# A change to a kernel

A Trainium2 kernel in raw Bass. Each change is traced through the code before it is run; then its result is given, and at the end why.

## The inputs

From the reference program:

~~~python
kernel_name = 'mk_adj_preln_d1_adj_r2_b8da49'
_drawn_inputs = setup_inputs
def setup_inputs(seed: int=0):
    np.random.seed(seed)
    _w = jnp.asarray
    def _rec_inputs():
        import jax
        import jax.numpy as jnp
        _gk = jax.random.key(seed)
        x = 7.22e-05 + 1 * jax.random.normal(jax.random.fold_in(_gk, 1), (32, 256, 1024), jnp.float32)
        _w = (1.0 + jnp.arange(256, dtype=jnp.float32)) ** (-0.5)
        _w = _w / _w.mean()
        _pij = jnp.clip(0.0078125 * _w[:, None] * _w[None, :], 0.0, 1.0)
        _a = jax.random.uniform(jax.random.fold_in(_gk, 2), (256, 256)) < _pij
        _a = jnp.logical_or(_a, jnp.swapaxes(_a, -1, -2))
        _a = jnp.logical_or(_a, jnp.eye(256, dtype=bool))
        _af = _a.astype(jnp.float32)
        _af = _af * jax.random.uniform(jax.random.fold_in(_gk, 3), (256, 256), jnp.float32, 0.05, 0.0885215)
        adj = _af
        return (x, adj)
    x, adj = _rec_inputs()
    def _L0_gnn_setup():
        import jax, jax.numpy as jnp
        import numpy as np
        B, S, N = (8, 256, 1024)
        HID = 256
        K = 8
        def _construct_adj(x, k):
            Bn, Sn, Nn = x.shape
            fv = x.mean(axis=1)
            nf = fv / jnp.linalg.norm(fv, axis=1, keepdims=True)
            sim = nf[:, :, None] * nf[:, None, :]
            kk = min(k, Nn - 1)
            _, idx = jax.lax.top_k(sim, kk + 1)
            idx = idx[..., 1:]
            b_ix = jnp.arange(Bn)[:, None, None]
            r_ix = jnp.arange(Nn)[None, :, None]
            adj = jnp.zeros((Bn, Nn, Nn), x.dtype).at[b_ix, r_ix, idx].set(1.0)
            adj = jnp.maximum(adj, jnp.swapaxes(adj, 1, 2))
            d = jnp.arange(Nn)
            adj = adj.at[:, d, d].set(1.0)
            return adj
        def _gc(x, adj, W, b):
            deg = adj.sum(axis=2, keepdims=True)
            deg = jnp.where(deg == 0, jnp.ones_like(deg), deg)
            h = x @ W.T + b
            return jnp.einsum('bij,bjh->bih', adj / deg, h)
        key = jax.random.key(seed)
        k0, k1, k2 = jax.random.split(key, 3)
        x = jax.random.normal(k0, (B, S, N), jnp.float32)
        W1 = jax.random.normal(k1, (HID, S), jnp.float32) * 0.02
        b1 = jnp.zeros((HID,), jnp.float32)
        W2 = jax.random.normal(k2, (S, HID), jnp.float32) * 0.02
        b2 = jnp.zeros((S,), jnp.float32)
        return {'x': x, 'W1': W1, 'b1': b1, 'W2': W2, 'b2': b2}
    _L0_gnn_all = _L0_gnn_setup()
    _L0_gnn_in = {k: v for k, v in _L0_gnn_all.items() if k in ('b1', 'b2')}
    del _L0_gnn_all
    return {'x': x, 'adj': adj, 'L0_gnn_b1': _L0_gnn_in['b1'], 'L0_gnn_b2': _L0_gnn_in['b2']}
def setup_inputs(seed=0):
    import zlib
    import numpy as np
    out = dict(_drawn_inputs(seed))
    spreads = {'L0_gnn_b1': (0.0, 0.555), 'L0_gnn_b2': (0.0, 0.1)}
    factors = {}
    for name, (base, spread) in spreads.items():
        noise = np.random.default_rng([zlib.crc32(name.encode()), seed]).standard_normal(out[name].shape)
        drawn = base * np.exp(spread * noise) if base else spread * noise
        out[name] = jnp.asarray(drawn.astype(out[name].dtype))
    for name, factor in factors.items():
        out[name] = (out[name] * factor).astype(out[name].dtype)
    return out
~~~

## The kernel

This version passes the check below. Parts that the changes do not touch are left out, as marked.

~~~python
import concourse.bass as bass
from concourse import mybir
from concourse.alu_op_type import AluOpType as ALU
from contextlib import ExitStack
ACT = mybir.ActivationFunctionType
AX = mybir.AxisListType
F32 = mybir.dt.float32
F16 = mybir.dt.float16
BF16 = mybir.dt.bfloat16
U32 = mybir.dt.uint32
B, S, N = 32, 256, 1024
P = 128
KC = S // P
HALF = 512
NH = N // HALF
TOPK = 8
NC = 8
NU = TOPK
U0 = 1
DEG = float(TOPK + 1)
EPS = 1e-5
BIG = 2.0 ** 100
PAD = 8
TK = 9
LANES = 32
PARTS = 3
GB = P // LANES
SIZES = (4,) * 8
NG = len(SIZES)
FIRST = [sum(SIZES[:g]) for g in range(NG)]
GROUP = [g for g in range(NG) for _ in range(SIZES[g])]
LANE = [n - FIRST[GROUP[n]] for n in range(B)]
NX, NHL, NHF = 12, 10, 3
RB = 8
RG = 3
HMAX = 32.0
TINY = 2.0 ** -40
ROOM = 2.0 ** 14
CLASS_WANT = (1, -2, 0, -3)
UMARK = 16.0
def node_class_constants():
# ... lines 42 to 65 left out
    base[:, 32:64] = np.tile(const, GB)
# ... lines 67 to 69 left out
C_BASE = C_PICK + 64
C_ISU = C_BASE + 96
C_MINE = C_ISU + GB
C_ALL = C_MINE + GB
def gnn_kernel(nc, x, adj_t, bias1, bias1_row, bias2_row, consts, out):
    x_v = x.rearrange("b (k p) n -> b p k n", p=P)
    out_v = out.rearrange("b (k p) n -> b p k n", p=P)
    with ExitStack() as ctx:
        def sb(name, shape, dt=F32):
            return ctx.enter_context(nc.sbuf_tensor(name, shape, dt))
        def sem(name):
            return ctx.enter_context(nc.semaphore(name))
# ... lines 82 to 144 left out
        ps = [ctx.enter_context(nc.psum_tensor(f"ps{i}", [P, KC, HALF], F32)) for i in range(3)]
        pf = ctx.enter_context(nc.psum_tensor("pf", [P, HALF], F32))
        pm = ctx.enter_context(nc.psum_tensor("pm", [P, HALF], F32))
# ... lines 148 to 151 left out
        def scal(i):
            return sc[:, i:i + 1]
# ... lines 154 to 179 left out
        n_ready = sem("n_ready")
        nd_ready = sem("nd_ready")
        rdeg_ready = sem("rdeg_ready")
        gathered = sem("gathered")
# ... lines 184 to 188 left out
        wq1_ready = sem("wq1_ready")
        v1_ready = sem("v1_ready")
        row_ps = sem("row_ps")
        row_x = sem("row_x")
        row_a = sem("row_a")
        row_t = sem("row_t")
# ... lines 195 to 205 left out
        l1_ps = sem("l1_ps")
        hi2_ready = sem("hi2_ready")
        lo2_ready = sem("lo2_ready")
        l2_ps = sem("l2_ps")
        done = sem("done")
        def batches(g):
            return range(FIRST[g], FIRST[g] + SIZES[g])
        def is_group(g):
            return 0 <= g < NG
        def is_batch(n):
            return 0 <= n < B
        def ends(g):
            if g < 0:
                return 0
            return FIRST[g] + SIZES[g] if g < NG else B
        def front(g, q):
            if g + 1 >= NG:
                return None
            n = max(ends(g + 1) - 1, 0) + q
            stop = max(ends(g + 2) - 1, 0) if g + 2 < NG else B
            return n if n < stop else None
        def unit(g, i):
            of = NH * SIZES[g]
            layer, u = (1, i) if i < of else (2, i - of)
            return layer, FIRST[g] + u // NH, u % NH
        def units(g, q):
            return [unit(g, i) for i in range(q * SIZES[g], (q + 1) * SIZES[g])] if is_group(g) else []
        def place(layer, n, half):
            g = GROUP[n]
            return 2 * NH * FIRST[g] + (layer - 1) * NH * SIZES[g] + NH * LANE[n] + half
        def unit_of_place(i):
            g = max(k for k in range(NG) if 2 * NH * FIRST[k] <= i)
            return unit(g, i - 2 * NH * FIRST[g])
        def hold(dve, s, value, column):
            dve.wait_ge(s, value)
            dve.memset(spare[:, column:column + 1], 0.0)
        block = ctx.enter_context(nc.Block())
        @block.sync
        def _(sp):
            def load(n):
                for k in range(KC):
                    sp.dma_start(xs[:, n % NX, k], x_v[n, :, k]).then_inc(x_in[n % NX][k], 16)
            load(0)
            for dst, src in ((wt[:], adj_t.rearrange("(k p) o -> p k o", p=P)), (cs[:], consts),
                             (b1[:], bias1), (b1r[:], bias1_row.to_broadcast([P, S])),
                             (b2r[:], bias2_row.to_broadcast([P, S]))):
                sp.dma_start(dst, src).then_inc(loaded, 16)
            for n in range(1, NX):
                load(n)
            for n in range(B):
                sp.wait_ge(done, NH * (n + 1))
                sp.dma_start(out_v[n], xs[:, n % NX]).then_inc(stored[n % NX], 16)
                if n >= 1 and n - 1 + NX < B:
                    sp.wait_ge(stored[(n - 1) % NX], 16 * ((n - 1) // NX + 1))
                    load(n - 1 + NX)
            for n in range(B - NX, B):
                sp.wait_ge(stored[n % NX], 16 * (n // NX + 1))
        @block.tensor
        def _(pe):
            pe.wait_ge(const_ready, 5)
            pe.wait_ge(wabs, 1)
            for k in range(KC):
                last = pe.matmul(pm_r, ones[:], wa[:, k], start=(k == 0), stop=(k == KC - 1))
            last.then_inc(wsum, 1)
            def main(layer, n, half):
                slot, cols = n % NHL, slice(half * HALF, (half + 1) * HALF)
                i = place(layer, n, half)
                if i >= 3:
                    was, m, h = unit_of_place(i - 3)
                    pe.wait_ge(lo2_ready if was == 1 else done, NH * m + h + 1)
                if layer == 1:
                    pe.wait_ge(lo_ready, KC * (n + 1))
                else:
                    pe.wait_ge(lo2_ready, NH * n + half + 1)
                    if half == 0:
                        pe.wait_ge(yu_put, n + 1)
                if i == 0:
                    pe.wait_ge(w_ready, 1)
                for m in range(KC):
                    o = slice(m * P, (m + 1) * P)
                    for k in range(KC):
                        for w, part in ((wh, 0), (wh, 1), (wl, 0)):
                            pe.matmul(ps[i % 3][:, m], w[:, k, o], hl[:, slot, part, k, cols],
                                      start=(k == 0 and w is wh and part == 0), stop=False)
            def rows(layer, n, half):
                g, cols = GROUP[n], slice(half * HALF, (half + 1) * HALF)
                i = place(layer, n, half)
                if half == 0:
                    pe.wait_ge(l1w_ready if layer == 1 else l2w_ready, GB * g + LANE[n] + 1)
                if half == 0 and n == FIRST[g]:
                    pe.wait_ge(onehot_ready, g + 1)
                w = (l1w if layer == 1 else l2w)[:, LANE[n]]
                for m in range(KC):
                    last = pe.matmul(ps[i % 3][:, m], w[:, m * P:(m + 1) * P], onehot[:, g % 2, cols],
                                     start=False, stop=True)
                last.then_inc(l1_ps if layer == 1 else l2_ps, 1)
            def means(g, half):
                cols = slice(half * HALF, (half + 1) * HALF)
                pe.wait_ge(lo_ready, KC * ends(g))
                if NH * g + half > 0:
                    pe.wait_ge(fv_copied, NH * g + half)
                for k in range(KC):
                    for part in range(2):
                        for n in batches(g):
                            o = slice(LANE[n] * LANES, (LANE[n] + 1) * LANES)
                            last = pe.matmul(pf[o, :], ones_h[:, 0:LANES], hl[:, n % NHL, part, k, cols],
                                             start=(k == 0 and part == 0), stop=(k == KC - 1 and part == 1))
                last.then_inc(fv_ready, 1)
            def class_sizes(g):
                pe.wait_ge(cr_ready, 2 * (g + 1))
                if g > 0:
                    pe.wait_ge(row_x, 2 * g)
                    pe.wait_ge(v1_ready, KC * g)
                pe.matmul(pm_n, ones_h[:], cr[:], start=True, stop=True).then_inc(n_ready, 1)
            def plain_rows(g):
                pe.wait_ge(q1r_ready, g + 1)
                pe.wait_ge(nd_ready, g + 1)
                for k in range(KC):
                    last = pe.matmul(pm_r, q1r[:, k].rearrange("p b c -> p (b c)"), wt[:, k],
                                     start=(k == 0), stop=(k == KC - 1))
                last.then_inc(row_ps, 1)
            def times_q1(g):
                pe.wait_ge(q1_ready, 4 * (g + 1))
                pe.wait_ge(row_x, 2 * g + 1)
                for m in range(KC):
                    for k in range(KC):
                        last = pe.matmul(pm_q[:, m], wt[:, k, m * P:(m + 1) * P], q1[:, k],
                                         start=(k == 0), stop=(k == KC - 1))
                last.then_inc(wq1_ready, 1)
            def times_q2(g):
                pe.wait_ge(q2_ready, KC * (g + 1))
                pe.wait_ge(v1_ready, KC * (g + 1))
                for k in range(KC):
                    last = pe.matmul(pm_r, q2[:, k].rearrange("p b c -> p (b c)"), wt[:, k],
                                     start=(k == 0), stop=(k == KC - 1))
                last.then_inc(row_ps, 1)
            for g in range(-2, NG):
                for i, u in enumerate(units(g, 0)):
                    main(*u)
                    rows(*u)
                    if i == 0:
                        times_q1(g)
                if is_group(g + 1):
                    means(g + 1, 0)
                if not is_group(g) and is_group(g + 1):
                    means(g + 1, 1)
                for i, u in enumerate(units(g, 1)):
                    main(*u)
                    rows(*u)
                    if i == 1 and is_group(g + 1):
                        means(g + 1, 1)
                third = units(g, 2)
                for u in third[:2]:
                    main(*u)
                if is_group(g):
                    times_q2(g)
                for u in third[2:3]:
                    main(*u)
                for u in third[:3]:
                    rows(*u)
                for u in third[3:]:
                    main(*u)
                    rows(*u)
                fourth = units(g, 3)
                for u in fourth[:1]:
                    main(*u)
                    rows(*u)
                if is_group(g + 1):
                    class_sizes(g + 1)
                for u in fourth[1:2]:
                    main(*u)
                    rows(*u)
                for u in fourth[2:3]:
                    main(*u)
                    rows(*u)
                if is_group(g + 1):
                    plain_rows(g + 1)
                for u in fourth[3:]:
                    main(*u)
                    rows(*u)
        @block.scalar
        def _(act):
            act.wait_ge(const_ready, 5)
            act.activation(spare[:, 6:7], eps[:], ACT.Sqrt)
            act.wait_ge(loaded, 16 * 5)
            act.activation(wa, wt[:], ACT.Abs).then_inc(wabs, 1)
            def prepare():
                act.wait_ge(scale_ready, 1)
                act.activation(wh[:], wt[:], ACT.Copy, scale=scal(S_)).then_inc(w_hi, 1)
            def root(n):
                if not is_batch(n):
                    return
                act.wait_ge(mv_done, KC * (n + 1))
                act.activation(std[:, n % RB], mv[:, n % RB, :, 1], ACT.Sqrt, bias=eps[:]
                               ).then_inc(std_ready, 1)
            def h_chunk(n, k):
                c = KC * n + k
                if k == 0:
                    act.wait_ge(coef_ready, n + 1)
                if c == NHF - 1:
                    act.wait_ge(wsum, 1)
                if c >= NHF:
                    act.wait_ge(lo_ready, c - NHF + 1)
                act.activation(hf[:, c % NHF], xs[:, n % NX, k], ACT.Relu, bias=nbias[:, n % RB, k:k + 1],
                               scale=rstd[:, n % RB, k:k + 1],
                               accum_out=s_all[:, GROUP[n] % RG, LANE[n], k:k + 1]).then_inc(h_ready, 1)
            def h_hi(n, k):
                c = KC * n + k
                act.wait_ge(h_ready, c + 1)
                if n >= NHL:
                    act.wait_ge(l2_ps, NH * (n - NHL + 1))
                act.activation(hl[:, n % NHL, 0, k], hf[:, c % NHF], ACT.Copy).then_inc(hi_ready, 1)
            def means_copy(g, half):
                act.wait_ge(fv_ready, NH * g + half + 1)
                if half == 0 and g > 0:
                    act.wait_ge(topk, TK * g)
                act.activation(fv[:, half * HALF:(half + 1) * HALF], pf[:], ACT.Copy).then_inc(fv_copied, 1)
            def y_hi(n, half):
                i, g = place(1, n, half), GROUP[n]
                act.wait_ge(l1_ps, NH * n + half + 1)
                for m in range(KC):
                    last = act.activation(hl[:, n % NHL, 0, m, half * HALF:(half + 1) * HALF], ps[i % 3][:, m],
                                          ACT.Relu, accum_out=acc[:, g % 2, half, m, LANE[n]:LANE[n] + 1])
                last.then_inc(hi2_ready, 1)
            def class_values(g):
                act.wait_ge(wq1_ready, g + 1)
                if g > 1:
                    act.wait_ge(q2_ready, KC * (g - 1))
                for m in range(KC):
                    act.activation(v1[:, g % 2, m], pm_q[:, m], ACT.Relu, bias=b1[:, m:m + 1]
                                   ).then_inc(v1_ready, 1)
            def split_rows(r):
                act.wait_ge(row_x, r + 1)
                act.activation(ra[:], rx[:], ACT.Copy).then_inc(row_a, 1)
                act.wait_ge(row_t, r + 1)
                act.activation(rb[:], rt[:], ACT.Copy).then_inc(row_b, 1)
            def make_h(n, k):
                if n is not None:
                    h_chunk(n, k)
                    h_hi(n, k)
            for g in range(-2, NG):
                for q in range(4):
                    n = front(g, q)
                    us = units(g, q) if q < 2 else []
                    if q == 0 and g == -2:
                        root(0)
                    if q == 1 and is_group(g + 1):
                        means_copy(g + 1, 0)
                    make_h(n, 0)
                    for u in us[0:1]:
                        y_hi(*u[1:])
                    if q == 0 and is_group(g):
                        class_values(g)
                    make_h(n, 1)
                    if q == 2 and is_group(g):
                        split_rows(2 * g + 1)
                    for u in us[1:2]:
                        y_hi(*u[1:])
                    if n is not None:
                        root(n + 1)
                    if q == 1 and is_group(g + 1):
                        means_copy(g + 1, 1)
                    for u in us[2:]:
                        y_hi(*u[1:])
                    if g == -2 and q == 1:
                        prepare()
                    if q == 3 and is_group(g + 1):
                        split_rows(2 * (g + 1))
        @block.gpsimd
        def _(pool):
            pool.memset(eps[:], EPS).then_inc(const_ready, 1)
            pool.memset(ones[:], 1.0).then_inc(const_ready, 1)
            pool.memset(q1r[:], 0.0).then_inc(const_ready, 1)
            pool.memset(q2[:], 0.0).then_inc(const_ready, 1)
            pool.memset(ones_h[:], 1.0).then_inc(const_ready, 1)
            NEWTON = 6
            def coefs(n):
                if not is_batch(n):
                    return
                base, s = NEWTON * n, n % RB
                var, mean, r = mv[:, s, :, 1], mv[:, s, :, 0], r0[:, s]
                pool.wait_ge(r0_ready, n + 1)
                pool.tensor_tensor(nw[:, 0], r, r, ALU.mult).then_inc(newton, 1)
                pool.tensor_scalar(nw[:, 1], var, EPS, 1.0, ALU.add, ALU.mult).then_inc(newton, 1)
                pool.tensor_scalar(nw[:, 4], mean, -1.0, 0.0, ALU.mult, ALU.add).then_inc(newton, 1)
                pool.wait_ge(newton, base + 2)
                pool.tensor_tensor(nw[:, 2], nw[:, 0], nw[:, 1], ALU.mult).then_inc(newton, 1)
                pool.wait_ge(newton, base + 4)
                pool.tensor_scalar(nw[:, 3], nw[:, 2], -0.5, 1.5, ALU.mult, ALU.add).then_inc(newton, 1)
                pool.wait_ge(newton, base + 5)
                pool.tensor_tensor(rstd[:, s], nw[:, 3], r, ALU.mult).then_inc(newton, 1)
                pool.wait_ge(newton, base + 6)
                pool.tensor_tensor(nbias[:, s], nw[:, 4], rstd[:, s], ALU.mult).then_inc(coef_ready, 1)
            def gather(n):
                g, j, slot = GROUP[n], LANE[n], n % NHL
                if n == FIRST[g]:
                    pool.wait_ge(idx_ready, g + 1)
                    if g > 0:
                        pool.wait_ge(sums_ready, 2 * g)
                        pool.wait_ge(q1_ready, 4 * g)
                with ExitStack() as regs:
                    at = [regs.enter_context(pool.register(f"at{n}_{t}")) for t in range(TOPK)]
                    pool.reg_load(at, idx[j * LANES:j * LANES + 1, 0:TOPK])
                    for t in range(TOPK):
                        v = pool.snap(at[t], min_val=0, max_val=N - 1)
                        pool.tensor_copy(gat[:, j, t], hl[:, slot, :, :, bass.ds(v, 1)].rearrange(
                            "p a k o -> p a (k o)")).then_inc(gathered, 1)
                pool.tensor_tensor(hu[:, j], hl[:, slot, 0, :, U0:U0 + NU], hl[:, slot, 1, :, U0:U0 + NU],
                                   ALU.add).then_inc(hu_ready, 1)
            def plain_q1(g):
                pool.wait_ge(sums_ready, 2 * g + 1)
                if g > 0:
                    pool.wait_ge(row_ps, 2 * g - 1)
                src = s_t[:].rearrange("p b k -> p k b").unsqueeze(3).to_broadcast([P, KC, GB, PARTS])
                dst = q1r[:, :, :, 0:PARTS * NC].rearrange("p k b (j c) -> p k b j c", c=NC)[:, :, :, :, 0]
                pool.tensor_scalar(dst, src, scal(S_), 1.0, ALU.mult, ALU.mult).then_inc(q1r_ready, 1)
            def class_q1(g):
                s = g % 2
                pool.wait_ge(sums_ready, 2 * (g + 1))
                pool.wait_ge(rdeg_ready, g + 1)
                if g > 0:
                    pool.wait_ge(wq1_ready, g)
                kb = "p b k -> p k b"
                q = q1[:, :, 0:32].rearrange("p k (b c) -> p k b c", b=GB)
                for src, cols in ((s_t[:], slice(0, NC, 4)), (s_u[:], slice(2, NC, 4)),
                                  (s_all[:, g % RG], slice(1, NC, 2))):
                    n = NC // cols.step
                    pool.tensor_tensor(q[:, :, :, cols],
                                       src.rearrange(kb).unsqueeze(3).to_broadcast([P, KC, GB, n]),
                                       rdeg[:, s, :, cols].unsqueeze(1).to_broadcast([P, KC, GB, n]),
                                       ALU.mult).then_inc(q1_ready, 1)
                full = [P, KC, GB, NU]
                pool.tensor_tensor(q1u[:], hu[:].rearrange("p b k u -> p k b u"),
                                   s_t[:].rearrange(kb).unsqueeze(3).to_broadcast(full), ALU.add
                                   ).then_inc(q1_step, 1)
                pool.tensor_scalar(rdeg9[:, s], rdeg[:, s], DEG, 1.0, ALU.mult, ALU.mult).then_inc(q1_step, 1)
                pool.tensor_scalar(kr[:], rdeg[:, s], DEG, scal(S_99), ALU.mult, ALU.mult).then_inc(q1_step, 1)
                pool.wait_ge(q1_step, 3 * (g + 1))
                pool.tensor_tensor(q1[:, :, 32:64].rearrange("p k (b u) -> p k b u", b=GB), q1u[:],
                                   rdeg[:, s, :, 4:5].unsqueeze(1).to_broadcast(full), ALU.mult
                                   ).then_inc(q1_ready, 1)
            STEPS = 12
            def class_sums(g):
                s = g % 2
                step = [STEPS * g]
                def add(o, a, b, op=ALU.add):
                    pool.tensor_tensor(o, a, b, op).then_inc(class_step, 1)
                    step[0] += 1
                    pool.wait_ge(class_step, step[0])
                n = nd[:, s, 0:32].rearrange("p (b c) -> p b c", b=GB)
                v = [v1[:, s, m, 0:32].rearrange("p (b c) -> p b c", b=GB) for m in range(KC)]
                vk = v1[:, s, :, 0:32].rearrange("p m (b c) -> p m b c", b=GB)
                o = p2
                pool.wait_ge(v1_ready, KC * (g + 1))
                for m in range(KC):
                    add(nv[:, m], n, v[m], op=ALU.mult)
                add(pt[:, 0], nv[:, :, :, 1], nv[:, :, :, 3])
                add(pt[:, 2], nv[:, :, :, 5], nv[:, :, :, 7])
                add(o[:, :, :, 0], pt[:, 0], pt[:, 2])
                add(o[:, :, :, 1], pt[:, 0], pt[:, 2])
                add(pt[:, 1], nv[:, :, :, 2], nv[:, :, :, 6])
                for c in (4, 5, 7):
                    add(o[:, :, :, c], o[:, :, :, 0], pt[:, 1])
                add(pt[:, 3], pt[:, 2], nv[:, :, :, 6])
                add(o[:, :, :, 2], pt[:, 3], vk[:, :, :, 2])
                pool.tensor_tensor(pt[:, 4], nv[:, :, :, 3], pt[:, 1], ALU.add).then_inc(p2_ready, 1)
                pool.tensor_tensor(pt[:, 5], nv[:, :, :, 1], vk[:, :, :, 3], ALU.add).then_inc(p2_ready, 1)
                pool.wait_ge(p2_ready, 4 * g + 2)
                pool.tensor_tensor(o[:, :, :, 6], pt[:, 4], pt[:, 2], ALU.add).then_inc(p2_ready, 1)
                pool.tensor_tensor(o[:, :, :, 3], pt[:, 5], pt[:, 3], ALU.add).then_inc(p2_ready, 1)
            USTEPS = 7
            def u_nodes(g):
                s, base = g % 2, USTEPS * g
                full = [P, KC, GB, NU]
                mask = nd[:, s, 64:96].rearrange("p (b u) -> p b u", b=GB)
                for m in range(KC):
                    pool.tensor_tensor(yu[:, m], v1[:, s, m, 32:64].rearrange("p (b u) -> p b u", b=GB), mask,
                                       ALU.mult).then_inc(u_step, 1)
# ... lines 584 to 600 left out
            def put_u(n):
                g = GROUP[n]
                if n == FIRST[g]:
                    pool.wait_ge(yhl_ready, 2 * (g + 1))
                pool.wait_ge(lo2_ready, NH * n + 1)
                pool.tensor_copy(hl[:, n % NHL, :, :, U0:U0 + NU], yhl[:, LANE[n]]).then_inc(yu_put, 1)
            LATE = 5
# ... lines 608 to 632 left out
            for g in range(-2, NG):
                for q in range(4):
                    n = front(g, q)
                    if g == -2 and q == 0:
                        coefs(0)
                    if q == 0 and is_group(g):
                        class_sums(g)
                        u_nodes(g)
                    if q < 2:
                        for layer, b, half in units(g, q):
                            if half == 0:
                                put_u(b)
                    if q == 2 and is_group(g):
                        late_sums(g)
                    if q == 2 and is_group(g + 1):
                        for b in batches(g + 1):
                            gather(b)
                    if q == 3 and is_group(g + 1):
                        plain_q1(g + 1)
                    if n is not None:
                        coefs(n + 1)
                    if q == 3 and is_group(g + 1):
                        class_q1(g + 1)
        @block.vector
        def _(dve):
            def stats(n, k, halves=(0, 1)):
                if n is None or not is_batch(n):
                    return
                dve.wait_ge(x_in[n % NX][k], 16 * (n // NX + 1))
                for half in halves:
                    dve.bn_stats(bn[:, n % 2, k, half], xs[:, n % NX, k, half * HALF:(half + 1) * HALF]
                                 ).then_inc(stats_done, 1)
            def mean_var(n):
                if n is None or not is_batch(n):
                    return
                hold(dve, stats_done, NH * KC * (n + 1), 0)
                for k in range(KC):
                    dve.bn_aggr(mv[:, n % RB, k], bn[:, n % 2, k].rearrange("p a c -> p (a c)")
                                ).then_inc(mv_done, 1)
            def root_inverse(n):
                if n is None or not is_batch(n):
                    return
                dve.wait_ge(std_ready, n + 1)
                dve.reciprocal(r0[:, n % RB], std[:, n % RB]).then_inc(r0_ready, 1)
            def h_lo(n, k):
                if n is None:
                    return
                c = KC * n + k
                dve.wait_ge(hi_ready, c + 1)
                dve.tensor_tensor(hl[:, n % NHL, 1, k], hf[:, c % NHF], hl[:, n % NHL, 0, k], ALU.subtract
                                  ).then_inc(lo_ready, 1)
            def y_lo(n, half):
                cols = slice(half * HALF, (half + 1) * HALF)
                dve.wait_ge(hi2_ready, NH * n + half + 1)
                dve.scalar_tensor_tensor(hl[:, n % NHL, 1, :, cols], ps[place(1, n, half) % 3][:], 0.0,
                                         hl[:, n % NHL, 0, :, cols], ALU.max, ALU.subtract
                                         ).then_inc(lo2_ready, 1)
            def final(n, half):
                cols = slice(half * HALF, (half + 1) * HALF)
                dve.wait_ge(l2_ps, NH * n + half + 1)
                dve.scalar_tensor_tensor(xs[:, n % NX, :, cols], ps[place(2, n, half) % 3][:], scal(S_C2),
                                         xs[:, n % NX, :, cols], ALU.mult, ALU.add).then_inc(done, 1)
            def top_a(g):
                base = TK * g
                dve.wait_ge(fv_copied, NH * (g + 1))
                dve.memset(fv[:, N:N + PAD], -1.0).then_inc(topk, 1)
                hold(dve, topk, base + 1, 1)
                dve.max(top[:, 0], fv[:]).then_inc(topk, 1)
                dve.tensor_scalar(kind[:], fv[:, 0:N], 0.0, None, ALU.is_gt).then_inc(topk, 1)
                dve.wait_ge(topk, base + 3)
                dve.memset(top[:, 0, 1:8], -1.0).then_inc(topk, 1)
            def top_b(g):
                hold(dve, topk, TK * g + 4, 2)
                dve.match_replace(fv[:], top[:, 0], fv[:], -1e-30).then_inc(topk, 1)
            def top_c(g):
                hold(dve, topk, TK * g + 5, 3)
                dve.max(top[:, 1], fv[:]).then_inc(topk, 1)
            def top_d(g):
                hold(dve, topk, TK * g + 6, 4)
                dve.max_index(idx[:], top[:, 1], fv[:]).then_inc(idx_ready, 1)
            def top_e(g):
                hold(dve, idx_ready, g + 1, 5)
                dve.match_replace(fv[:], top[:, 1], fv[:], -3.0).then_inc(topk, 1)
            def kinds(g):
                base = TK * g
                dve.wait_ge(topk, base + 7)
                dve.scalar_tensor_tensor(kind[:], fv[:, 0:N], 0.0, kind[:], ALU.min, ALU.add).then_inc(topk, 1)
                dve.wait_ge(topk, base + 8)
                dve.tensor_scalar(kind[:, U0:U0 + NU], kind[:, U0:U0 + NU], UMARK, None, ALU.add
                                  ).then_inc(topk, 1)
            def classes(g):
                dve.wait_ge(topk, TK * (g + 1))
                dve.tensor_scalar(onehot[:, g % 2], kind[:], cs[:, C_WANT:C_WANT + 1], None, ALU.is_equal,
                                  ALU.add, accum_out=count[:]).then_inc(onehot_ready, 1)
            def class_counts(g):
                dve.wait_ge(onehot_ready, g + 1)
                dve.tensor_scalar(cr[:, 0:64], cs[:, C_PICK:C_PICK + 64], count[:], None, ALU.mult
                                  ).then_inc(cr_ready, 1)
                full = [P, GB, NU]
                dve.tensor_tensor(cr[:, 64:96].rearrange("p (b u) -> p b u", b=GB),
                                  onehot[:, g % 2, U0:U0 + NU].unsqueeze(1).to_broadcast(full),
                                  cs[:, C_ISU:C_ISU + GB].unsqueeze(2).to_broadcast(full), ALU.mult
                                  ).then_inc(cr_ready, 1)
            def class_degrees(g):
                dve.wait_ge(n_ready, g + 1)
                dve.tensor_tensor(nd[:, g % 2], pm_n, cs[:, C_BASE:C_BASE + 96], ALU.add).then_inc(nd_ready, 1)
            def inverse_degrees(g):
                dve.wait_ge(nd_ready, g + 1)
                dve.reciprocal(rdeg[:, g % 2].rearrange("p b c -> p (b c)"), nd[:, g % 2, 32:64]
                               ).then_inc(rdeg_ready, 1)
            def top_sums(g):
                dve.wait_ge(gathered, TOPK * ends(g))
                dve.tensor_reduce(s_t[:], gat[:].rearrange("p b u a k -> p b k (u a)"), AX.X, ALU.add
                                  ).then_inc(sums_ready, 1)
            def u_sums(g):
                dve.wait_ge(hu_ready, ends(g))
                dve.tensor_reduce(s_u[:], hu[:], AX.X, ALU.add).then_inc(sums_ready, 1)
            def rows_x(r):
                dve.wait_ge(row_ps, r + 1)
                dve.tensor_tensor(rx[:], pm_r, (b1r if r % 2 == 0 else b2r)[:], ALU.add).then_inc(row_x, 1)
            def rows_t(r):
                dve.wait_ge(row_a, r + 1)
                dve.scalar_tensor_tensor(rt[:], ra[:], cs[:, C_NEG1:C_NEG1 + 1], rx[:], ALU.mult, ALU.add
                                         ).then_inc(row_t, 1)
            def rows_w(r):
                dve.wait_ge(row_b, r + 1)
                out_w, ready = (l1w, l1w_ready) if r % 2 == 0 else (l2w, l2w_ready)
                dve.scalar_tensor_tensor(lw[:, r % 2], rb[:], cs[:, C_NEG2:C_NEG2 + 1], rt[:],
                                         ALU.mult, ALU.add).then_inc(row_w, 1)
                dve.wait_ge(row_w, r + 1)
                for b in range(GB):
                    dve.tensor_scalar(out_w[:, b], lw[:, r % 2], cs[:, C_MINE + b:C_MINE + b + 1], None, ALU.mult
                                      ).then_inc(ready, 1)
            def make_scale():
                step = [0]
                def then(instruction):
                    instruction.then_inc(scale_step, 1)
                    step[0] += 1
                def settle():
                    dve.wait_ge(scale_step, step[0])
                dve.wait_ge(loaded, 16 * 5)
                then(dve.tensor_reduce(bound[:, 0:1], b1r[:], AX.X, ALU.max))
                then(dve.tensor_reduce(bound[:, 1:2], b1r[:], AX.X, ALU.min))
                then(dve.memset(expo[:, 0:1], 0x7F800000))
                dve.wait_ge(wsum, 1)
                then(dve.tensor_reduce(bound[:, 2:3], pm_r, AX.X, ALU.max))
                settle()
                then(dve.scalar_tensor_tensor(bound[:, 3:4], bound[:, 1:2], -1.0, bound[:, 0:1], ALU.mult, ALU.max))
                settle()
                then(dve.scalar_tensor_tensor(bound[:, 4:5], bound[:, 2:3], HMAX, bound[:, 3:4], ALU.mult, ALU.add))
                settle()
                then(dve.tensor_scalar(bound[:, 3:4], bound[:, 4:5], DEG, TINY, ALU.mult, ALU.max))
                settle()
                then(dve.tensor_tensor(expo[:, 1:2], bound[:, 3:4].bitcast(U32), expo[:, 0:1], ALU.bitwise_and))
                settle()
                then(dve.tensor_tensor(expo[:, 2:3], expo[:, 1:2], expo[:, 0:1], ALU.bitwise_xor))
                settle()
                power, inverse = expo[:, 1:2].bitcast(F32), expo[:, 2:3].bitcast(F32)
                then(dve.tensor_scalar(scal(S_), inverse, ROOM / 2, None, ALU.mult))
                then(dve.tensor_scalar(scal(S_I), power, 1 / ROOM, None, ALU.mult))
                settle()
                then(dve.tensor_scalar(scal(S_9), scal(S_), DEG, None, ALU.mult))
                then(dve.tensor_scalar(scal(S_9I), scal(S_I), 1 / DEG, None, ALU.mult))
                then(dve.scalar_tensor_tensor(scal(S_99), scal(S_), DEG, scal(S_), ALU.mult, ALU.mult))
                then(dve.scalar_tensor_tensor(scal(S_C2), scal(S_I), 1 / DEG ** 2, scal(S_I), ALU.mult, ALU.mult))
                settle()
                then(dve.tensor_scalar(scal(S_81), scal(S_99), DEG, None, ALU.mult))
                then(dve.tensor_scalar(plain9[:], cs[:, C_PLAIN:C_PLAIN + 1], scal(S_9), None, ALU.mult))
                dve.wait_ge(scale_step, step[0])
                dve.tensor_scalar(b1r[:], b1r[:], plain9[:], cs[:, C_SHUT:C_SHUT + 1], ALU.mult, ALU.add
                                  ).then_inc(scale_ready, 1)
                dve.tensor_scalar(b2r[:], b2r[:], scal(S_81), None, ALU.mult).then_inc(scale_ready, 1)
            def weights_lo():
                dve.wait_ge(w_hi, 1)
                dve.scalar_tensor_tensor(wl[:], wt[:], scal(S_), wh[:], ALU.mult, ALU.subtract).then_inc(w_ready, 1)
            stats(0, 0)
            stats(0, 1)
            mean_var(0)
            root_inverse(0)
            for g in range(-2, NG):
                here, to = is_group(g), is_group(g + 1)
                n, us = front(g, 0), units(g, 0)
                after = None if n is None else n + 1
                for u in units(g - 1, 3)[3:]:
                    final(*u[1:])
                stats(after, 0)
                h_lo(n, 0)
                for u in us[:1]:
                    y_lo(*u[1:])
                stats(after, 1)
                mean_var(after)
                h_lo(n, 1)
                for u in us[1:2]:
                    y_lo(*u[1:])
                root_inverse(after)
                for u in us[2:]:
                    y_lo(*u[1:])
                n, us = front(g, 1), units(g, 1)
                after = None if n is None else n + 1
                if g == -2:
                    make_scale()
                stats(after, 0)
                h_lo(n, 0)
                for u in us[:1]:
                    y_lo(*u[1:])
                stats(after, 1)
                mean_var(after)
                h_lo(n, 1)
                for u in us[1:2]:
                    y_lo(*u[1:])
                root_inverse(after)
                if to:
                    top_a(g + 1)
                for u in us[2:3]:
                    y_lo(*u[1:])
                if to:
                    top_b(g + 1)
                    top_c(g + 1)
                for u in us[3:]:
                    y_lo(*u[1:])
                if to:
                    top_d(g + 1)
                n, us = front(g, 2), units(g, 2)
                after = None if n is None else n + 1
                stats(after, 0)
                if here:
                    rows_x(2 * g + 1)
                stats(after, 1, (0,))
                if here:
                    rows_t(2 * g + 1)
                stats(after, 1, (1,))
                if here:
                    rows_w(2 * g + 1)
                mean_var(after)
                for u in us[:1]:
                    final(*u[1:])
                h_lo(n, 0)
                root_inverse(after)
                for u in us[1:2]:
                    final(*u[1:])
                h_lo(n, 1)
                if g == -2:
                    weights_lo()
                for u in us[2:3]:
                    final(*u[1:])
                if to:
                    top_e(g + 1)
                    kinds(g + 1)
                for u in us[3:]:
                    final(*u[1:])
                n, us = front(g, 3), units(g, 3)
                after = None if n is None else n + 1
                if to:
                    top_sums(g + 1)
                    u_sums(g + 1)
                    classes(g + 1)
                    class_counts(g + 1)
                h_lo(n, 0)
                for u in us[:1]:
                    final(*u[1:])
                if to:
                    class_degrees(g + 1)
                    inverse_degrees(g + 1)
                stats(after, 0)
                stats(after, 1)
                mean_var(after)
                h_lo(n, 1)
                for u in us[1:2]:
                    final(*u[1:])
                root_inverse(after)
                if to:
                    rows_x(2 * (g + 1))
                for u in us[2:3]:
                    final(*u[1:])
                if to:
                    rows_t(2 * (g + 1))
                    rows_w(2 * (g + 1))
            for u in units(NG - 1, 3)[3:]:
                final(*u[1:])
_OUT = (B, S, N)
def kernel(x, adj, L0_gnn_b1, L0_gnn_b2):
    import numpy as np
    import concourse.bacc as bacc
    from concourse.bass_utils import run_bass_kernel_spmd
    nc = bacc.Bacc("TRN2", target_bir_lowering=False, num_devices=1, dynamic_dma_scratch_size=1024)
    arrays = {
        "x_dram": np.ascontiguousarray(x),
        "adj_t_dram": np.ascontiguousarray(np.asarray(adj).T),
        "b1_dram": np.ascontiguousarray(np.asarray(L0_gnn_b1).reshape(KC, P).T),
        "b1_row_dram": np.ascontiguousarray(np.asarray(L0_gnn_b1).reshape(1, S)),
        "b2_row_dram": np.ascontiguousarray(np.asarray(L0_gnn_b2).reshape(1, S)),
        "consts_dram": node_class_constants(),
    }
    args = [nc.dram_tensor(name, a.shape, mybir.dt.from_np(a.dtype), kind="ExternalInput").ap()
            for name, a in arrays.items()]
    out = nc.dram_tensor("out_dram", _OUT, F32, kind="ExternalOutput").ap()
    gnn_kernel(nc, *args, out)
    r = run_bass_kernel_spmd(nc, [arrays], core_ids=[0])
    return r.results[0]["out_dram"]
~~~

## The check

Each version is built for the chip and then run in the instruction-level simulator with its race detector on. The run must end, and the outputs must be finite and agree with the reference within bounds. A version can fail by a data race, a semaphore race, a deadlock, NaN or inf, wrong values, a read of memory that it has not written, or a refusal by the build. The simulator fills memory that was never written with NaN and refuses most reads of bytes that still belong to an earlier tile.

## Change 1, to the kernel above

~~~diff
--- before.py
+++ after.py
@@ -313,20 +313,19 @@
                 last.then_inc(fv_ready, 1)
             def class_sizes(g):
                 pe.wait_ge(cr_ready, 2 * (g + 1))
-                if g > 0:
-                    pe.wait_ge(row_x, 2 * g)
-                    pe.wait_ge(v1_ready, KC * g)
+                pe.wait_ge(row_x, 2 * g + 1)
                 pe.matmul(pm_n, ones_h[:], cr[:], start=True, stop=True).then_inc(n_ready, 1)
             def plain_rows(g):
                 pe.wait_ge(q1r_ready, g + 1)
-                pe.wait_ge(nd_ready, g + 1)
+                if g > 0:
+                    pe.wait_ge(row_x, 2 * g)
                 for k in range(KC):
                     last = pe.matmul(pm_r, q1r[:, k].rearrange("p b c -> p (b c)"), wt[:, k],
                                      start=(k == 0), stop=(k == KC - 1))
                 last.then_inc(row_ps, 1)
             def times_q1(g):
                 pe.wait_ge(q1_ready, 4 * (g + 1))
-                pe.wait_ge(row_x, 2 * g + 1)
+                pe.wait_ge(nd_ready, g + 1)
                 for m in range(KC):
                     for k in range(KC):
                         last = pe.matmul(pm_q[:, m], wt[:, k, m * P:(m + 1) * P], q1[:, k],
@@ -371,15 +370,12 @@
                     main(*u)
                     rows(*u)
                 if is_group(g + 1):
-                    class_sizes(g + 1)
-                for u in fourth[1:2]:
-                    main(*u)
-                    rows(*u)
-                for u in fourth[2:3]:
+                    plain_rows(g + 1)
+                for u in fourth[1:3]:
                     main(*u)
                     rows(*u)
                 if is_group(g + 1):
-                    plain_rows(g + 1)
+                    class_sizes(g + 1)
                 for u in fourth[3:]:
                     main(*u)
                     rows(*u)
@@ -459,6 +455,8 @@
                     make_h(n, 1)
                     if q == 2 and is_group(g):
                         split_rows(2 * g + 1)
+                    if q == 3 and is_group(g + 1):
+                        split_rows(2 * (g + 1))
                     for u in us[1:2]:
                         y_hi(*u[1:])
                     if n is not None:
@@ -469,8 +467,6 @@
                         y_hi(*u[1:])
                     if g == -2 and q == 1:
                         prepare()
-                    if q == 3 and is_group(g + 1):
-                        split_rows(2 * (g + 1))
         @block.gpsimd
         def _(pool):
             pool.memset(eps[:], EPS).then_inc(const_ready, 1)
@@ -873,6 +869,9 @@
                 h_lo(n, 1)
                 if g == -2:
                     weights_lo()
+                if to and here:
+                    top_sums(g + 1)
+                    u_sums(g + 1)
                 for u in us[2:3]:
                     final(*u[1:])
                 if to:
@@ -883,30 +882,32 @@
                 n, us = front(g, 3), units(g, 3)
                 after = None if n is None else n + 1
                 if to:
+                    classes(g + 1)
+                    class_counts(g + 1)
+                if to and not here:
                     top_sums(g + 1)
                     u_sums(g + 1)
-                    classes(g + 1)
-                    class_counts(g + 1)
-                h_lo(n, 0)
+                stats(after, 0)
                 for u in us[:1]:
                     final(*u[1:])
                 if to:
-                    class_degrees(g + 1)
-                    inverse_degrees(g + 1)
-                stats(after, 0)
+                    rows_x(2 * (g + 1))
+                h_lo(n, 0)
+                if to:
+                    rows_t(2 * (g + 1))
                 stats(after, 1)
+                if to:
+                    rows_w(2 * (g + 1))
                 mean_var(after)
-                h_lo(n, 1)
                 for u in us[1:2]:
                     final(*u[1:])
                 root_inverse(after)
+                h_lo(n, 1)
                 if to:
-                    rows_x(2 * (g + 1))
+                    class_degrees(g + 1)
+                    inverse_degrees(g + 1)
                 for u in us[2:3]:
                     final(*u[1:])
-                if to:
-                    rows_t(2 * (g + 1))
-                    rows_w(2 * (g + 1))
             for u in units(NG - 1, 3)[3:]:
                 final(*u[1:])
 _OUT = (B, S, N)
~~~

### Trace

1. Hunks in order.
- `class_sizes`: waits `row_x>=2g`, `v1_ready>=2g` replaced by `row_x>=2g+1`; writes `pm_n`.
- `plain_rows`: `nd_ready>=g+1` replaced by `row_x>=2g`; writes `pm_r`.
- `times_q1`: `row_x>=2g+1` replaced by `nd_ready>=g+1`; writes `pm_q`.
- PE loop: `plain_rows(g+1)` and `class_sizes(g+1)` swap places.
- ACT: `split_rows(2(g+1))` moves ahead of `root(n+1)`; `ra`, `rb`, `row_x`, `row_t`.
- DVE q=2: `top_sums`, `u_sums` move ahead of `top_e` for g>=0; `gat`, `hu`, `s_t`, `s_u`, `sums_ready`.
- DVE q=3: `rows_x/t/w` early, `h_lo(n,0)` after `rows_x`, `class_degrees` late; `stats`, `mean_var` shift.

2. The views `pm_r`, `pm_n`, `pm_q` and the dtypes are defined in left-out lines. The printed `pm` is [128,512] fp32, 2 KiB, one bank. The Trainium skill, "PSUM — Partial Sum Buffer", says two engines on one bank and quadrant collide even at disjoint columns. New order per group G: `plain_rows`, `rows_x(2G)`, `class_sizes`, `class_degrees`, `times_q1`, `class_values`, `times_q2`, `rows_x(2G+1)`. Each link has a wait: `row_ps>=2G+1`, `row_x>=2G+1`, `n_ready`, `nd_ready>=G+1`, `wq1_ready`, `v1_ready>=2(G+1)`, `row_ps>=2G+2`, then `row_x>=2(G+1)` in `plain_rows(G+1)`. The dropped `v1_ready` wait is implied by the one in `times_q2(G-1)`. For G=0, the `make_scale` read of `pm_r` precedes `top_sums(0)` on DVE, which feeds `q1r_ready` through `sums_ready`. The bank stays serial.

3. Can the new order cycle? Trip g=-1, q=3, n=`front(-1,3)`=6. DVE: `classes(0)`, `class_counts(0)`, `top_sums(0)`, `u_sums(0)`, `stats(7,0)`, `rows_x(0)` waiting `row_ps>=1`. Pool: `gather(0..3)` needs `idx_ready>=1`, given at q=1; `plain_q1(0)` needs `sums_ready>=1` and stands before `coefs(7)`. PE `plain_rows(0)` then runs. ACT `make_h(6,1)`, chunk c=13, waits `lo_ready>=11`, given by `h_lo(5,0)` at q=2. `split_rows(0)` supplies `row_a`; `root(7)` waits `mv_done>=16` from `mean_var(7)`, which follows `rows_w(0)`, itself fed by that earlier `split_rows`. No cycle.

4. Trip g=0. q=2: `top_sums(1)` waits `gathered>=64`; Pool's `late_sums(0)` comes first, its body partly left out; `gather(4)` waits `idx_ready>=2`, `sums_ready>=2`, `q1_ready>=4`, all from earlier steps. q=3, units (2,2,0),(2,2,1),(2,3,0),(2,3,1), places 12..15, n=10. `main` at place 12 waits `done>=2`, from the q=2 finals. `h_hi(10,0)` waits `l2_ps>=2`, from q=2. Place 14 waits `done>=4` (q=2), place 15 `done>=5` from `final(2,0)`, ahead of `rows_x(2)`. `class_sizes(1)` waits `row_x>=3`, given by `rows_x(2)`. Trip g=6 has n=`front(6,3)`=None and fewer waits; g=7 has `to` false. The waits are all met.

5. Moved `top_sums(1)` overwrites `s_t`: the readers `class_q1(0)` are covered by `q1_ready>=4` in `gather(4)`, `plain_q1(0)` by `q1r_ready` through `row_ps`, which DVE awaited. That hazard is closed.

6. `rows_w(2(g+1))` now writes `l1w` earlier; PE `rows(1,..)` of group g read it at q=0,1 and DVE's `y_lo` waits on `hi2_ready` after `l1_ps`. `nd[:, s]`, `rdeg[:, s]` are two slots; the later write only widens the gap. `cr` is rewritten by `class_counts(G+1)` after DVE waited `n_ready>=G+1`.

7. Do `rx`, `ra`, `rt`, `rb`, `lw` stay ordered? `rows_x(2g+2)` follows `rows_w(2g+1)`, which waited `row_b` and `row_w`; ACT's reads of `rx` and `rt` are complete by then. `lw[:,0]` was last read by the `l1w` writes of the earlier group, which PE awaited before raising `l1_ps`. Ordered.

8. `q1r` rewritten by `plain_q1(G)` after `row_ps>=2G-1`, unchanged count order: `plain_rows(G)` gives 2G+1, `times_q2(G)` 2G+2. Matches `rows_x(r)` waiting r+1.

9. `onehot[:, (g+1)%2]` and `count`, written by `classes(g+1)` now without `top_sums` just before it. An earlier `onehot` slot reader is `rows` of group g-1, closed by `l2_ps` waits in `final`. `count` read by `class_counts(g)` is covered by `cr_ready` then `n_ready`.

10. `bn[:, n%2]`: `stats(after,0)` now precedes `h_lo(n,0)`. Slot 11%2=1 was last read by `mean_var(9)`; DVE since waited `std_ready>=10`, which follows `mv_done>=20`. `hf` slot c%3: `h_chunk` c=21 waits `lo_ready>=19`, unchanged. With `h_lo(n,1)` after `root_inverse(after)`, `root(11)` needs only `mean_var(11)`, already issued, so no stall loop arises.

11. `hu` written by Pool `gather` and read by `u_sums` after `hu_ready>=ends`; the next `gather` waits `sums_ready>=2g`. `s_u` overwritten by `u_sums(1)` after `top_sums(1)` passed the `gathered` wait behind `q1_ready>=4`. Semaphore totals per group do not change, and each counter keeps its increment order on a single engine.

12. No certain fault was found. The riskiest new access is `class_sizes(G)` writing the `pm` bank just after DVE reads `pm_r`, closed by `pe.wait_ge(row_x, 2 * g + 1)`; next is `plain_rows(G)`, closed by `pe.wait_ge(row_x, 2 * g)`. The remaining doubt lies in the partly hidden `late_sums` ahead of `gather`, now awaited earlier by DVE. The forecast is a pass.

Verdict before the run: it passes the check (chance of passing: 80 in 100).

### Result

The version passed the check. It also gave the right result on a Trainium2 chip.

## Why change 1 passed

A near version deadlocked:

~~~text
DeadlockException: Deadlock detected!
simulate(): machine quiescent with 27 timeline(s) still parked — deadlock:
  core 0 I-279: parked on SemWait { wait: SyncWait { sync_type: semaphore, id: 177, ant_name: Some("l1w_ready"), wait_mode: sem_ge_imm, wait_value: Some(1), wait_reg: None }, receive_overhead_ns: 12 }
  core 0 I-2891: parked on SemWait { wait: SyncWait { sync_type: semaphore, id: 146, ant_name: Some("mv_done"), wait_mode: sem_ge_imm, wait_value: Some(16), wait_reg: None }, receive_overhead_ns: 8 }
[cut]
~~~

From that version to this one:

~~~diff
--- before.py
+++ after.py
@@ -456,4 +456,6 @@
                     if q == 2 and is_group(g):
                         split_rows(2 * g + 1)
+                    if q == 3 and is_group(g + 1):
+                        split_rows(2 * (g + 1))
                     for u in us[1:2]:
                         y_hi(*u[1:])
@@ -466,6 +468,4 @@
                     if g == -2 and q == 1:
                         prepare()
-                    if q == 3 and is_group(g + 1):
-                        split_rows(2 * (g + 1))
         @block.gpsimd
         def _(pool):
~~~

The version holds because the waits of each q=3 step form no cycle. The rule comes from the code: a raw Bass `wait_ge` holds everything behind it on that engine, so the waits of ACT and DVE on each other must form no cycle. The change moves `rows_t(2 * (g + 1))` and `rows_w(2 * (g + 1))` ahead of `mean_var(after)` on DVE. They wait on `row_a` and `row_b`, which only ACT's `split_rows` increments. The line that keeps it right is `if q == 3 and is_group(g + 1): split_rows(2 * (g + 1))`, placed before `root(n + 1)`.

The near version left that call after `root(n + 1)`. At g=-1, q=3, `front` gives n=6, so ACT parks in `root(7)` on `mv_done >= KC * (n + 1)` = 16, the value in the message (I-2891). `mean_var(7)` stands behind `rows_t(0)`, which waits `row_a >= 1` from the `split_rows(0)` that ACT never reaches; DVE's own parked wait is likely in the cut part. I-279, parked on `l1w_ready >= 1`, is PE's first `rows`, starved because `rows_w(0)` never runs. In the kernel before the change the late call was safe: `mean_var(after)` came before `rows_x`, `rows_t` and `rows_w` there.

The trace in hindsight. The forecast was right. Step 3 decided it: it found `root(7)` waiting `mv_done>=16` from `mean_var(7)`, behind `rows_w(0)`, fed by the `split_rows(0)` now issued earlier, the very cycle of the near version. Step 4 is right in "Place 14 waits `done>=4` (q=2)": place 14 looks at place 11, unit (2,1,1), `done>=4`, and that `final` stands in `us[3:]` of q=2, so the count holds; Step 2 rested on left-out lines for `pm_r`, `pm_n`, `pm_q` lying in `pm`; steps 4 and 12 rested on the partly left-out `late_sums`. The pass settles that `late_sums` ahead of `gather` does not stall the earlier `top_sums`, and that the detector saw no race on those views.

To carry over. When a raw Bass change moves a DVE step that waits on ACT (`row_a`, `row_b`) ahead of a DVE step that ACT waits on (`mv_done`), list both engines' instructions for the first trip in program order. Check that ACT's supplying call stands before its own wait on the later DVE step.
